# A change to a kernel

A Trainium2 kernel in Tile. Each change is traced through the code before it is run; then its result is given, and at the end why.

## The inputs

From the reference program:

~~~python
kernel_name = 'mk_prb_d1_jaxref_r4_b26716'
_drawn_inputs = setup_inputs
def setup_inputs(seed: int=0):
    np.random.seed(seed)
    _w = jnp.asarray
    def _L0_attn_setup():
        import jax, jax.numpy as jnp
        import numpy as np
        import math
        D_MODEL = 512
        NUM_HEADS = 16
        HEAD_DIM = D_MODEL // NUM_HEADS
        key = jax.random.key(seed)
        k_x, k_wqkv, k_bqkv, k_wo, k_bo = jax.random.split(key, 5)
        B, S = (2, 512)
        scale = 1.0 / math.sqrt(D_MODEL)
        return {'x': jax.random.normal(k_x, (B, S, D_MODEL), dtype=jnp.float32), 'w_qkv': jax.random.normal(k_wqkv, (3 * D_MODEL, D_MODEL), dtype=jnp.float32) * scale, 'b_qkv': jax.random.normal(k_bqkv, (3 * D_MODEL,), dtype=jnp.float32) * 0.01, 'w_out': jax.random.normal(k_wo, (D_MODEL, D_MODEL), dtype=jnp.float32) * scale, 'b_out': jax.random.normal(k_bo, (D_MODEL,), dtype=jnp.float32) * 0.01}
    _L0_attn_in = _L0_attn_setup()
    def _L0_ffn_setup():
        import jax, jax.numpy as jnp
        import numpy as np
        HIDDEN = 512
        INTER = 1408
        B, S = (2, 512)
        def _ternary(key, shape):
            return jax.random.randint(key, shape, -1, 2).astype(jnp.float32)
        key = jax.random.key(seed)
        ks = jax.random.split(key, 7)
        x = jax.random.normal(ks[0], (B, S, HIDDEN), dtype=jnp.float32)
        gate_w = _ternary(ks[1], (INTER, HIDDEN))
        up_w = _ternary(ks[2], (INTER, HIDDEN))
        down_w = _ternary(ks[3], (HIDDEN, INTER))
        gate_s = jax.random.uniform(ks[4], (INTER,), minval=0.01, maxval=0.1, dtype=jnp.float32)
        up_s = jax.random.uniform(ks[5], (INTER,), minval=0.01, maxval=0.1, dtype=jnp.float32)
        down_s = jax.random.uniform(ks[6], (HIDDEN,), minval=0.01, maxval=0.1, dtype=jnp.float32)
        return {'x': x, 'gate_w': gate_w, 'up_w': up_w, 'down_w': down_w, 'gate_s': gate_s, 'up_s': up_s, 'down_s': down_s}
    _L0_ffn_in = _L0_ffn_setup()
    _d = {'L0_attn_x': _L0_attn_in['x'], 'L0_attn_w_qkv': _L0_attn_in['w_qkv'], 'L0_attn_b_qkv': _L0_attn_in['b_qkv'], 'L0_attn_w_out': _L0_attn_in['w_out'], 'L0_attn_b_out': _L0_attn_in['b_out'], 'L0_ffn_gate_w': _L0_ffn_in['gate_w'], 'L0_ffn_up_w': _L0_ffn_in['up_w'], 'L0_ffn_down_w': _L0_ffn_in['down_w'], 'L0_ffn_gate_s': _L0_ffn_in['gate_s'], 'L0_ffn_up_s': _L0_ffn_in['up_s'], 'L0_ffn_down_s': _L0_ffn_in['down_s']}
    _x0 = _d['L0_attn_x']
    _d['L0_attn_x'] = jax.random.normal(jax.random.fold_in(jax.random.key(seed), 1), (16, 512, 512), dtype=_x0.dtype)
    del _x0
    return _d
def setup_inputs(seed=0):
    import zlib
    import numpy as np
    out = dict(_drawn_inputs(seed))
    spreads = {}
    factors = {'L0_attn_b_qkv': 8.0, 'L0_attn_b_out': 8.0}
    for name, (base, spread) in spreads.items():
        noise = np.random.default_rng([zlib.crc32(name.encode()), seed]).standard_normal(out[name].shape)
        drawn = base * np.exp(spread * noise) if base else spread * noise
        out[name] = jnp.asarray(drawn.astype(out[name].dtype))
    for name, factor in factors.items():
        out[name] = (out[name] * factor).astype(out[name].dtype)
    return out
~~~

## The kernel

This version passes the check below. Parts that the changes do not touch are left out, as marked.

~~~python
import math
from contextlib import ExitStack
import concourse.bass as bass
import concourse.tile as tile
from concourse import mybir
from concourse.masks import make_identity
from concourse._compat import with_exitstack
F16 = mybir.dt.float16
F32 = mybir.dt.float32
I32 = mybir.dt.int32
AF = mybir.ActivationFunctionType
ALU = mybir.AluOpType
AX = mybir.AxisListType
PSUM = bass.MemoryType.PSUM
NB, S, D = 16, 512, 512
H, HD = 16, 32
I = 1408
P = 128
KC = D // P
IC = I // P
NT = S // P
NG = H // 4
EPS = 1e-5
KROW = 99
def newton_rsqrt(nc, y, v, t):
    yi = y.bitcast(I32)
    nc.vector.tensor_scalar(yi, v.bitcast(I32), 1, None, ALU.logical_shift_right)
    nc.vector.tensor_scalar(yi, yi, -1, 0x5F3759DF, ALU.mult, ALU.add)
    for _ in range(3):
        nc.vector.scalar_tensor_tensor(t, v, -0.5, y, ALU.mult, ALU.mult)
        nc.vector.tensor_tensor(t, t, y, ALU.mult)
        nc.vector.scalar_tensor_tensor(y, t, 1.5, y, ALU.add, ALU.mult)
@with_exitstack
def fast_path(ctx, tc, good, x, wqkvT, bqk, bv, woT, bo, wgT, wuT, wdT, gs, us, dsc, out):
    nc = tc.nc
    pool = lambda name, **kw: ctx.enter_context(tc.tile_pool(name=name, bufs=1, **kw))
# ... lines 37 to 46 stand in the diff
    make_identity(nc, ident)
    ident16 = cp.tile([P, P], F16, name="ident16")
    nc.vector.tensor_copy(ident16, ident)
    sel = cp.tile([32, 4, P], F16, name="sel")
    sel16 = cp.tile([32, 16], F32, name="sel16")
    nc.vector.tensor_tensor(sel16, ident[0:32, 0:16], ident[0:32, 16:32], ALU.add)
    nc.vector.tensor_copy(
        sel.rearrange("p i (j d) -> p (i j) d", j=4), sel16.unsqueeze(2).to_broadcast([32, 16, 32])
    )
    mask = cp.tile([P, 512], mybir.dt.bfloat16, name="mask")
    nc.gpsimd.memset(mask, 0.0)
    nc.gpsimd.affine_select(
        mask[:, 384:512], mask[:, 384:512], [[-1, P]], ALU.is_ge, -1e30, base=0, channel_multiplier=1
    )
    bqk_c = cp.tile([P, 8], F32, name="bqk_c")
    nc.sync.dma_start(bqk_c, bqk)
    nc.vector.tensor_scalar(bqk_c[:, 0:4], bqk_c[:, 0:4], 16.0 / math.sqrt(HD), None, ALU.mult)
    nc.vector.tensor_scalar(bqk_c[:, 4:8], bqk_c[:, 4:8], 8.0, None, ALU.mult)
    bv_b = cp.tile([P, 512], F32, name="bv_b")
    nc.sync.dma_start(bv_b, bv.partition_broadcast(P))
    nc.vector.tensor_scalar(bv_b, bv_b, 32.0, None, ALU.mult)
    bo_b = cp.tile([P, 512], F32, name="bo_b")
    nc.sync.dma_start(bo_b, bo.partition_broadcast(P))
    ds_b = cp.tile([P, 512], F32, name="ds_b")
    nc.sync.dma_start(ds_b, dsc.partition_broadcast(P))
    flags = cp.tile([P, 48], F32, name="flags")
    vmin = cp.tile([P, NT], F32, name="vmin")
    nc.gpsimd.memset(vmin, 3e38)
    gsus = tmp32("gsus")
    gs_c, us_c = gsus[:, 0:IC], gsus[:, IC : 2 * IC]
    nc.sync.dma_start(gs_c, gs)
    nc.sync.dma_start(us_c, us)
    def absmax(col, src, axis=AX.X):
        nc.vector.tensor_reduce(flags[:, col : col + 1], src, axis, ALU.max, apply_absolute_value=True)
    absmax(42, bqk_c[:, 0:4])
    absmax(43, bqk_c[:, 4:8])
    absmax(44, bv_b)
    absmax(45, gs_c)
    absmax(46, us_c)
    gt_c = cp.tile([P, IC], F32, name="gt_c")
    nc.vector.tensor_scalar(gt_c, gs_c, 2.0 ** -11, None, ALU.mult)
    gu_c = cp.tile([P, IC], F32, name="gu_c")
    nc.vector.scalar_tensor_tensor(gu_c, gs_c, 2.0 ** -17, us_c, ALU.mult, ALU.mult)
    NS = 2
    QSt = [cp.tile([P, 4, 512], F16, name=f"QS{n}") for n in range(NS)]
    KSt = [cp.tile([P, 4, 512], F16, name=f"KS{n}") for n in range(NS)]
    for n in range(NS):
        nc.gpsimd.memset(KSt[n][96:99], 2.0 ** -9)
        nc.gpsimd.memset(KSt[n][96:98], 4.0)
        nc.gpsimd.memset(KSt[n][96:97], 8192.0)
    wq_h = cp.tile([P, KC, 3 * D], F16, name="wq_h")
    wq_l = cp.tile([P, KC, 3 * D], F16, name="wq_l")
    wo_h = cp.tile([P, KC, D], F16, name="wo_h")
    wo_l = cp.tile([P, KC, D], F16, name="wo_l")
    wg = cp.tile([P, KC, I], F16, name="wg")
    wu = cp.tile([P, KC, I], F16, name="wu")
    wd = cp.tile([P, IC, D], F16, name="wd")
    def load_split(src, h, l, name):
        n = src.shape[1]
        t = tmp32(name)
        nc.sync.dma_start(t[:, :n], src)
        nc.scalar.mul(h, t[:, :n], 256.0)
        nc.vector.scalar_tensor_tensor(l, t[:, :n], 256.0, h, ALU.mult, ALU.subtract)
    def load_exact(src, h, col, name):
        n = src.shape[1]
        t = tmp32(name)
        nc.sync.dma_start(t[:, :n], src)
        nc.scalar.copy(h, t[:, :n])
        nc.vector.scalar_tensor_tensor(
            t[:, :n], t[:, :n], 1.0, h, ALU.mult, ALU.not_equal, accum_out=flags[:, col : col + 1]
        )
    def load_wqkv(part):
        for kc in range(KC):
            load_split(
                wqkvT[kc * P : (kc + 1) * P, part * 512 : part * 512 + 512],
                wq_h[:, kc, part * 512 : part * 512 + 512],
                wq_l[:, kc, part * 512 : part * 512 + 512],
                f"wst_{part}_{kc}",
            )
    def load_wo():
        for kc in range(KC):
            load_split(woT[kc * P : (kc + 1) * P, :], wo_h[:, kc, :], wo_l[:, kc, :], f"wo_{kc}")
    def load_gu(c0):
        c1 = min(c0 + 512, I)
        for kc in range(KC):
            load_exact(wgT[kc * P : (kc + 1) * P, c0:c1], wg[:, kc, c0:c1], 3 * kc + c0 // 512, f"wg_{kc}_{c0}")
            load_exact(wuT[kc * P : (kc + 1) * P, c0:c1], wu[:, kc, c0:c1], 12 + 3 * kc + c0 // 512, f"wu_{kc}_{c0}")
# ... lines 134 to 191 stand in the diff
        for which in (0, 1):
            h, l = st[b].pop(("qk", g, which))
# ... lines 194 to 394 stand in the diff
        m = cp.tile([48, 1], F32, name="flag_max")
        nc.vector.tensor_reduce(m, ps[:48, :P], AX.X, ALU.max)
        ps1 = mm("flagR")
        nc.tensor.transpose(ps1[:1, :48], m, ident[:48, :48])
        lim = tmp32("limits")[:1, :144].rearrange("o (k n) -> o k n", k=3)
        lo, hi, ok = lim[:, 0, :], lim[:, 1, :], lim[:, 2, :]
        nc.gpsimd.memset(lo, -3e38)
        nc.gpsimd.memset(lo[:, 38:42], 4.0)
        nc.gpsimd.memset(lo[:, 45:47], 2.0 ** -6)
        nc.gpsimd.memset(hi, 0.0)
        nc.gpsimd.memset(hi[:, 35:38], 1.0)
        nc.gpsimd.memset(hi[:, 38:42], 256.0)
        nc.gpsimd.memset(hi[:, 42:43], 64 * 16.0 / math.sqrt(HD))
        nc.gpsimd.memset(hi[:, 43:44], 64 * 8.0)
        nc.gpsimd.memset(hi[:, 44:45], 64 * 32.0)
        nc.gpsimd.memset(hi[:, 45:47], 0.12)
        nc.gpsimd.memset(hi[:, 47:48], -(2.0 ** -40))
        nc.vector.tensor_tensor(lo, ps1[:1, :48], lo, ALU.is_ge)
        nc.vector.tensor_tensor(hi, ps1[:1, :48], hi, ALU.is_le)
        nc.vector.tensor_tensor(ok, lo, hi, ALU.mult)
# ... lines 415 to 495 stand in the diff
    pool = lambda name, n, **kw: ctx.enter_context(tc.tile_pool(name=name, bufs=n, **kw))
    cp, wk, tp = pool("g_const", 1), pool("g_work", 1), pool("g_tmp", 2)
    pp = pool("g_psum", 2, space=PSUM)
    mm = lambda name: pp.tile([P, 512], F32, tag="mm", name=name)
    ident = cp.tile([P, P], F32, name="g_ident")
    make_identity(nc, ident)
    mask = cp.tile([P, 512], F32, name="g_mask")
    nc.gpsimd.memset(mask, 0.0)
    nc.gpsimd.affine_select(
        mask[:, 384:512], mask[:, 384:512], [[-1, P]], ALU.is_ge, -3e38, base=0, channel_multiplier=1
    )
    wq_s = cp.tile([P, KC, 3 * D], F32, name="g_wq")
    wo_s = cp.tile([P, KC, D], F32, name="g_wo")
    wg_s = cp.tile([P, KC, I], F32, name="g_wg")
    wu_s = cp.tile([P, KC, I], F32, name="g_wu")
    wd_s = cp.tile([P, IC, D], F32, name="g_wd")
    for dst, src in ((wq_s, wqkvT), (wo_s, woT), (wg_s, wgT), (wu_s, wuT), (wd_s, wdT)):
        nc.sync.dma_start(dst, src.rearrange("(k p) f -> p k f", p=P))
    b_c = cp.tile([P, 8], F32, name="g_bqk")
    gs_c = cp.tile([P, IC], F32, name="g_gs")
    us_c = cp.tile([P, IC], F32, name="g_us")
    for dst, src in ((b_c, bqk), (gs_c, gs), (us_c, us)):
        nc.sync.dma_start(dst, src)
    bv_b = cp.tile([P, 512], F32, name="g_bv")
    bo_b = cp.tile([P, 512], F32, name="g_bo")
    ds_b = cp.tile([P, 512], F32, name="g_ds")
    for dst, src in ((bv_b, bv), (bo_b, bo), (ds_b, dsc)):
        nc.sync.dma_start(dst, src.partition_broadcast(P))
    with tc.For_i(0, NB, 1) as b:
        xT = wk.tile([P, KC, 512], F32, name="g_xT")
        qk = wk.tile([P, 8, 512], F32, name="g_qk")
        v = wk.tile([P, NT, 512], F32, name="g_v")
        o = wk.tile([P, KC, 512], F32, name="g_o")
        hd = wk.tile([P, IC, 512], F32, name="g_hd")
        for tb in range(NT):
            xc = tp.tile([P, 512], F32, name=f"g_x{tb}", tag="t")
            nc.sync.dma_start(xc, x[bass.ds(b, 1), tb * P : (tb + 1) * P, :].rearrange("o p f -> (o p) f"))
            bs = tp.tile([P, 6], F32, name=f"g_bs{tb}", tag="bs")
            mv = tp.tile([P, 2], F32, name=f"g_mv{tb}", tag="mv")
            r = tp.tile([P, 3], F32, name=f"g_r{tb}", tag="r")
            nc.vector.bn_stats(bs, xc)
            nc.vector.bn_aggr(mv, bs)
            nc.vector.tensor_scalar(r[:, 0:1], mv[:, 1:2], EPS, None, ALU.add)
            newton_rsqrt(nc, r[:, 1:2], r[:, 0:1], r[:, 2:3])
            nc.vector.tensor_scalar(xc, xc, mv[:, 0:1], r[:, 1:2], ALU.subtract, ALU.mult)
            ps = mm(f"g_tr{tb}")
            for kc in range(KC):
                nc.tensor.transpose(ps[:, kc * P : (kc + 1) * P], xc[:, kc * P : (kc + 1) * P], ident)
            nc.scalar.copy(
                xT[:, :, tb * P : (tb + 1) * P], ps.rearrange("p (k n) -> p k n", k=KC)
            )
        for c in range(8):
            ps = mm(f"g_qk{c}")
            for kc in range(KC):
                nc.tensor.matmul(
                    ps, wq_s[:, kc, c * P : (c + 1) * P], xT[:, kc, :], start=(kc == 0), stop=(kc == KC - 1)
                )
            nc.scalar.activation(qk[:, c, :], ps, AF.Identity, bias=b_c[:, c : c + 1])
        for tb in range(NT):
            ps = mm(f"g_v{tb}")
            for kc in range(KC):
                nc.tensor.matmul(
                    ps,
                    xT[:, kc, tb * P : (tb + 1) * P],
                    wq_s[:, kc, 2 * D : 3 * D],
                    start=(kc == 0),
                    stop=(kc == KC - 1),
                )
            nc.vector.tensor_tensor(v[:, tb, :], ps, bv_b, ALU.add)
        for c in range(KC):
            av = pp.tile([P, 512], F32, tag="av", name=f"g_av{c}")
            for j in range(4):
                rows = slice(32 * j, 32 * j + 32)
                for i in range(NT):
                    n = (i + 1) * P
                    tag = f"{c}_{j}_{i}"
                    ps = mm(f"g_s{tag}")
# ... lines 573 to 580 left out
                    sc = tp.tile([P, 512], F32, tag="t", name=f"g_sc{tag}")
                    m = tp.tile([P, 2], F32, tag="m", name=f"g_m{tag}")
                    nc.vector.scalar_tensor_tensor(
                        sc[:, :n], ps[:, :n], 1.0 / math.sqrt(HD), mask[:, 512 - n :], ALU.mult, ALU.add
# ... lines 585 to 608 left out
        for ic in range(IC):
            pss = []
# ... lines 611 to 623 left out
        for tb in range(NT):
# ... lines 625 to 632 left out
            xr = tp.tile([P, 512], F32, tag="pT", name=f"g_xr{tb}")
# ... lines 634 to 650 left out
def kernel(**inputs):
# ... lines 652 to 677 left out
    for (name, v) in feeds:
        v = np.ascontiguousarray(v)
        arrays["in_" + name] = v
        aps.append(nc.dram_tensor("in_" + name, v.shape, mybir.dt.from_np(v.dtype), kind="ExternalInput").ap())
    o = nc.dram_tensor("out_0", (NB, S, D), F32, kind="ExternalOutput").ap()
    with tile.TileContext(nc, schedule_with_timeline_sim=True) as tc:
        _program(tc, dict(zip((n for n, _ in feeds), aps)), o)
    r = run_bass_kernel_spmd(nc, [arrays], core_ids=[0])
    return r.results[0]["out_0"]
~~~

## The check

Each version is built for the chip and then run in the instruction-level simulator with its race detector on. The run must end, and the outputs must be finite and agree with the reference within bounds. A version can fail by a data race, a semaphore race, a deadlock, NaN or inf, wrong values, a read of memory that it has not written, or a refusal by the build. The simulator fills memory that was never written with NaN and refuses most reads of bytes that still belong to an earlier tile. Tile gives a tile its slot at its first write; tiles of one tag take their slots in the order in which the code first writes them, while other ready work may be reordered; a deadlock over slots is found when the kernel is built. The race detector takes semaphore waits and drains, with what follows from them, as order. Queue order serves between TensorE's matmuls and transposes, except in the row-tile case below; on another engine it does not order a compute instruction's write after an earlier compute instruction's read, whatever the distance. It also counts as data races, when nothing orders them, two engines on one PSUM bank and 32-partition quadrant, reads included; two matmuls from different row tiles of one tiling mode into one bank and quadrant; and two Pool instructions in which different Q7 cores both read or both write the same 16 partitions, the cores being counted from each operand's start partition. A wait on an engine's compute instruction covers its earlier compute instructions. Most reads of SBUF or PSUM bytes last written under another tensor's name are refused, padding included.

## Change 1, to the kernel above

~~~diff
--- before.py
+++ after.py
@@ -37,10 +37,10 @@
     cp = pool("const")
     wk = pool("work")
     pp = pool("psum", space=PSUM)
-    def tmp32(name):
-        return wk.tile([P, 512], F32, tag="tmp32", name=name, bufs=8)
+    def tmp32(name, tag="tmp32", bufs=4):
+        return wk.tile([P, 512], F32, tag=tag, name=name, bufs=bufs)
     def tmp16(name):
-        return wk.tile([P, 512], F16, tag="tmp16", name=name, bufs=5)
+        return wk.tile([P, 512], F16, tag="tmp16", name=name, bufs=4)
     def mm(name, dt=F32):
         return pp.tile([P, 512], dt, tag="mm", name=name, bufs=3)
     ident = cp.tile([P, P], F32, name="ident")
@@ -134,58 +134,105 @@
     def load_wd():
         for ic in range(IC):
             load_exact(wdT[ic * P : (ic + 1) * P, :], wd[:, ic, :], 24 + ic, f"wd_{ic}")
-    st = {}
-    def ln_stats(b):
-        xs = []
-        mv = wk.tile([P, NT, 2], F32, tag="mv", name=f"mv_{b}", bufs=2)
-        bs = wk.tile([P, NT, 6], F32, tag="bs", name=f"bs_{b}", bufs=1)
+    events = []
+    def at(when, fn, *a):
+        events.append((when, len(events), fn, a))
+    class Fill:
+        def __init__(self):
+            self.items, self.total = [], 0.0
+        def pe(self, dur, fn, *a):
+            self.items.append((dur, fn, a))
+            self.total += dur
+        def after(self, lag, fn, *a):
+            self.items.append((None, fn, a, lag))
+        def place(self, t0, length):
+            t, k = t0, length / max(self.total, 1e-9)
+            for it in self.items:
+                if it[0] is None:
+                    at(t + it[3], it[1], *it[2])
+                else:
+                    at(t, it[1], *it[2])
+                    t += it[0] * k
+    def mm_group(f, ps, ops, piece=4):
+        n = len(ops)
+        def run(k0, k1):
+            for k in range(k0, k1):
+                l, r = ops[k]()
+                nc.tensor.matmul(ps(), l, r, start=(k == 0), stop=(k == n - 1))
+        for k0 in range(0, n, piece):
+            k1 = min(k0 + piece, n)
+            f.pe(0.2135 * (k1 - k0), run, k0, k1)
+    class Lazy:
+        def __init__(self, make):
+            self.make, self.t = make, None
+        def __call__(self):
+            if self.t is None:
+                self.t = self.make()
+            return self.t
+    st = [dict() for _ in range(NB)]
+    grp = {}
+    def ln_load(b):
+        s = st[b]
+        s["xs"] = []
         for tb in range(NT):
             xc = wk.tile([P, 512], F32, tag="xc", name=f"xc_{b}_{tb}", bufs=4)
             nc.sync.dma_start(xc, x[b, tb * P : (tb + 1) * P, :])
-            nc.vector.bn_stats(bs[:, tb, :], xc)
-            nc.vector.bn_aggr(mv[:, tb, :], bs[:, tb, :])
-            xs.append(xc)
-        sm = lambda n, dt=F32: wk.tile([P, NT], dt, tag="ln_" + n, name=f"ln_{n}_{b}", bufs=2)
-        v, y, t = sm("v"), sm("y"), sm("t")
-        nc.vector.tensor_scalar(v, mv[:, :, 1], EPS, 2.0 ** -20, ALU.add, ALU.mult)
-        nc.vector.tensor_tensor(vmin, vmin, mv[:, :, 1], ALU.min)
+            s["xs"].append(xc)
+        s["mv"] = wk.tile([P, NT, 2], F32, tag="mv", name=f"mv_{b}", bufs=2)
+        s["bs"] = wk.tile([P, NT, 6], F32, tag="bs", name=f"bs_{b}", bufs=1)
+    def ln_stat(b, tb):
+        s = st[b]
+        nc.vector.bn_stats(s["bs"][:, tb, :], s["xs"][tb])
+        nc.vector.bn_aggr(s["mv"][:, tb, :], s["bs"][:, tb, :])
+    def ln_rstd(b):
+        s = st[b]
+        v, y, t = (wk.tile([P, NT], F32, tag="ln_" + n, name=f"ln_{n}_{b}", bufs=1) for n in "vyt")
+        nc.vector.tensor_scalar(v, s["mv"][:, :, 1], EPS, 2.0 ** -20, ALU.add, ALU.mult)
+        nc.vector.tensor_tensor(vmin, vmin, s["mv"][:, :, 1], ALU.min)
         newton_rsqrt(nc, y, v, t)
-        for tb in range(NT):
-            nc.vector.tensor_scalar(
-                xs[tb], xs[tb], mv[:, tb, 0:1], y[:, tb : tb + 1], ALU.subtract, ALU.mult
-            )
-        st[b] = dict(xs=xs)
-        st[b]["xh"] = wk.tile([P, KC, 512], F16, tag="xh", name=f"xh_{b}", bufs=2)
-        st[b]["xl"] = wk.tile([P, KC, 512], F16, tag="xl", name=f"xl_{b}", bufs=2)
-    def ln_tr(b, kc):
-        s = st[b]
-        ps = mm(f"lnT_{b}_{kc}")
-        for tb in range(NT):
-            nc.tensor.transpose(
-                ps[:, tb * P : (tb + 1) * P], s["xs"][tb][:, kc * P : (kc + 1) * P], ident
-            )
-        nc.scalar.copy(s["xh"][:, kc, :], ps)
-        nc.vector.tensor_tensor(s["xl"][:, kc, :], ps, s["xh"][:, kc, :], ALU.subtract)
-    def qk_proj(b, g, which):
+        s["rstd"] = y
+    def ln_norm(b, tb):
+        s = st[b]
+        xc = s["xs"][tb]
+        nc.vector.tensor_scalar(
+            xc, xc, s["mv"][:, tb, 0:1], s["rstd"][:, tb : tb + 1], ALU.subtract, ALU.mult
+        )
+    def ln_tr(f, b, kc):
+        s = st[b]
+        ps = Lazy(lambda: mm(f"lnT_{b}_{kc}"))
+        def tr():
+            if kc == 0:
+                s["xh"] = wk.tile([P, KC, 512], F16, tag="xh", name=f"xh_{b}", bufs=2)
+                s["xl"] = wk.tile([P, KC, 512], F16, tag="xl", name=f"xl_{b}", bufs=2)
+            for tb in range(NT):
+                nc.tensor.transpose(
+                    ps()[:, tb * P : (tb + 1) * P], s["xs"][tb][:, kc * P : (kc + 1) * P], ident
+                )
+        f.pe(0.45, tr)
+        f.after(0.3, lambda: nc.scalar.copy(s["xh"][:, kc, :], ps()))
+        f.after(1.0, lambda: nc.vector.tensor_tensor(s["xl"][:, kc, :], ps(), s["xh"][:, kc, :], ALU.subtract))
+    def qk_proj(f, b, g, which):
         s = st[b]
         off = which * 512 + g * P
-        ps = mm(f"qk_{b}_{g}_{which}")
-        n = 0
-        for w, xx in ((wq_h, "xh"), (wq_h, "xl"), (wq_l, "xh")):
-            for kc in range(KC):
-                nc.tensor.matmul(
-                    ps, w[:, kc, off : off + P], s[xx][:, kc, :], start=(n == 0), stop=(n == 11)
-                )
-                n += 1
-        t = tmp32(f"qkt_{b}_{g}_{which}")
+        nm = f"{b}_{g}_{which}"
+        ps = Lazy(lambda: mm("qk_" + nm))
+        t = Lazy(lambda: tmp32("qkt_" + nm))
+        h = Lazy(lambda: tmp16("qkh_" + nm))
+        l = Lazy(lambda: tmp16("qkl_" + nm))
+        mm_group(
+            f,
+            ps,
+            [
+                (lambda w=w, xx=xx, kc=kc: (w[:, kc, off : off + P], s[xx][:, kc, :]))
+                for w, xx in ((wq_h, "xh"), (wq_h, "xl"), (wq_l, "xh"))
+                for kc in range(KC)
+            ],
+        )
         sc = 2.0 ** -14 / math.sqrt(HD) if which == 0 else 2.0 ** -15
-        nc.scalar.activation(
-            t, ps, AF.Identity, bias=bqk_c[:, 4 * which + g : 4 * which + g + 1], scale=sc
-        )
-        h = tmp16(f"qkh_{b}_{g}_{which}")
-        l = tmp16(f"qkl_{b}_{g}_{which}")
-        nc.vector.tensor_copy(h, t)
-        nc.gpsimd.tensor_tensor(l, t, h, ALU.subtract)
+        bias = bqk_c[:, 4 * which + g : 4 * which + g + 1]
+        f.after(0.3, lambda: nc.scalar.activation(t(), ps(), AF.Identity, bias=bias, scale=sc))
+        f.after(1.2, lambda: nc.vector.tensor_copy(h(), t()))
+        f.after(1.8, lambda: nc.gpsimd.tensor_tensor(l(), t(), h(), ALU.subtract))
         s[("qk", g, which)] = (h, l)
     def qk_place(b, g):
         slot = (b * NG + g) % NS
@@ -194,201 +241,242 @@
             dst = (QSt if which == 0 else KSt)[slot]
             order = (h, h, l) if which == 0 else (h, l, h)
             for r, src in enumerate(order):
-                nc.sync.dma_start(dst[32 * r : 32 * r + 32], src)
-    def v_proj(b, tb):
-        s = st[b]
+                nc.sync.dma_start(dst[32 * r : 32 * r + 32], src())
+    def v_proj(f, b, tb):
+        s = st[b]
+        ps = Lazy(lambda: mm(f"v_{b}_{tb}"))
+        t = Lazy(lambda: tmp32(f"vt_{b}_{tb}"))
         if tb == 0:
-            s["vh"] = wk.tile([P, NT, 512], F16, tag="vh", name=f"vh_{b}", bufs=2)
-            s["vl"] = wk.tile([P, NT, 512], F16, tag="vl", name=f"vl_{b}", bufs=2)
-        ps = mm(f"v_{b}_{tb}")
-        n = 0
-        for xx, w in (("xh", wq_h), ("xh", wq_l), ("xl", wq_h)):
-            for kc in range(KC):
-                nc.tensor.matmul(
-                    ps,
-                    s[xx][:, kc, tb * P : (tb + 1) * P],
-                    w[:, kc, 1024:1536],
-                    start=(n == 0),
-                    stop=(n == 11),
-                )
-                n += 1
-        t = tmp32(f"vt_{b}_{tb}")
-        nc.vector.scalar_tensor_tensor(t, ps, 2.0 ** -13, bv_b, ALU.mult, ALU.add)
-        nc.vector.tensor_copy(s["vh"][:, tb, :], t)
-        nc.gpsimd.tensor_tensor(s["vl"][:, tb, :], t, s["vh"][:, tb, :], ALU.subtract)
-    sm_ = {}
-    def s1_step(b, g, j, i):
-        key = (b, g)
+            s["vh"] = Lazy(lambda: wk.tile([P, NT, 512], F16, tag="vh", name=f"vh_{b}", bufs=2))
+            s["vl"] = Lazy(lambda: wk.tile([P, NT, 512], F16, tag="vl", name=f"vl_{b}", bufs=2))
+        mm_group(
+            f,
+            ps,
+            [
+                (lambda w=w, xx=xx, kc=kc: (s[xx][:, kc, tb * P : (tb + 1) * P], w[:, kc, 1024:1536]))
+                for xx, w in (("xh", wq_h), ("xh", wq_l), ("xl", wq_h))
+                for kc in range(KC)
+            ],
+        )
+        def cast():
+            nc.vector.scalar_tensor_tensor(t(), ps(), 2.0 ** -13, bv_b, ALU.mult, ALU.add)
+            nc.vector.tensor_copy(s["vh"]()[:, tb, :], t())
+        f.after(0.3, cast)
+        f.after(
+            1.5, lambda: nc.gpsimd.tensor_tensor(s["vl"]()[:, tb, :], t(), s["vh"]()[:, tb, :], ALU.subtract)
+        )
+    def s1_step(when, b, g, j, i):
         slot = (b * NG + g) % NS
-        if key not in sm_:
-            sm_[key] = dict(
-                negm=wk.tile([P, 16], F32, tag="negm", name=f"negm_{b}_{g}", bufs=2),
-                den=wk.tile([P, 16], F32, tag="den", name=f"den_{b}_{g}", bufs=2),
-            )
         c = j * 4 + i
         n = (i + 1) * P
-        ps = pp.tile([P, 512], F32, tag="s1", name=f"s1_{b}_{g}_{j}_{i}", bufs=2)
-        nc.tensor.matmul(
-            ps[:, :n],
-            QSt[slot][0:96, j, i * P : (i + 1) * P],
-            KSt[slot][0:96, j, 0:n],
-            start=True,
-            stop=True,
-        )
-        negm, den = sm_[key]["negm"], sm_[key]["den"]
-        nc.vector.tensor_tensor_reduce(
-            ps[:, :n], ps[:, :n], mask[:, 512 - n :], -(2.0 ** -7), 3e38, ALU.add, ALU.min, negm[:, c : c + 1]
-        )
-        nc.scalar.activation(
-            ps[:, :n], ps[:, :n], AF.Exp, bias=negm[:, c : c + 1], scale=-1.0, accum_out=den[:, c : c + 1]
-        )
-    def s1_fin(b, g):
-        slot = (b * NG + g) % NS
-        d = sm_[(b, g)]
-        negm, den = d["negm"], d["den"]
-        pc = wk.tile([P, 80], F16, tag="pc", name=f"pc_{b}_{g}", bufs=2)
-        r1 = wk.tile([P, 16], F32, tag="r1", name=f"r1_{b}_{g}", bufs=1)
-        r2 = wk.tile([P, 16], F32, tag="r2", name=f"r2_{b}_{g}", bufs=1)
-        nc.vector.tensor_scalar(pc[:, 32:48], negm, 2.0 ** -6, None, ALU.mult)
-        nc.vector.scalar_tensor_tensor(r1, pc[:, 32:48], -64.0, negm, ALU.mult, ALU.add)
-        nc.vector.tensor_scalar(pc[:, 48:64], r1, 32.0, None, ALU.mult)
-        nc.vector.scalar_tensor_tensor(r2, pc[:, 48:64], -(2.0 ** -5), r1, ALU.mult, ALU.add)
-        nc.vector.tensor_scalar(pc[:, 64:80], r2, 2.0 ** 16, None, ALU.mult)
-        rd = wk.tile([P, 16], F32, tag="rd", name=f"rd_{b}_{g}", bufs=1)
-        nc.vector.reciprocal(
-            rd.rearrange("p (i j) -> p j i", i=4), den.rearrange("p (j i) -> p j i", i=4)
-        )
-        nc.vector.tensor_scalar(pc[:, 0:16], rd, 512.0, None, ALU.mult)
-        nc.vector.scalar_tensor_tensor(pc[:, 16:32], rd, 512.0, pc[:, 0:16], ALU.mult, ALU.subtract)
-        ps = mm(f"mT_{b}_{g}", F16)
-        nc.tensor.transpose(ps[:80, :P], pc, ident16)
-        mT = wk.tile([80, P], F16, tag="mT", name=f"mTs_{b}_{g}", bufs=2)
-        nc.vector.tensor_copy(mT, ps[:80, :P])
-        nc.sync.dma_start(QSt[slot][96:99].rearrange("p j (i c) -> p (j i) c", i=4), mT[32:80])
-        d["rT"] = mT[0:32]
-    def s2_step(b, g, kb, js):
-        d = sm_[(b, g)]
-        slot = (b * NG + g) % NS
-        n = S - kb * P
-        w = n * len(js)
-        ps = pp.tile([P, 512], F32, tag="s2", name=f"s2_{b}_{g}_{kb}_{js[0]}", bufs=2)
-        for u, j in enumerate(js):
+        ps = Lazy(lambda: pp.tile([P, 512], F32, tag="s1", name=f"s1_{b}_{g}_{j}_{i}", bufs=2))
+        d = grp[(b, g)]
+        def score():
             nc.tensor.matmul(
-                ps[:, u * n : (u + 1) * n],
-                KSt[slot][0:KROW, j, kb * P : (kb + 1) * P],
-                QSt[slot][0:KROW, j, kb * P : 512],
+                ps()[:, :n],
+                QSt[slot][0:96, j, i * P : (i + 1) * P],
+                KSt[slot][0:96, j, 0:n],
                 start=True,
                 stop=True,
             )
-        p32 = tmp32(f"p_{b}_{g}_{kb}_{js[0]}")
-        nc.scalar.activation(p32[:, :w], ps[:, :w], AF.Exp, scale=2.0 ** -7)
-        dg = p32[:, :w].rearrange("p (u n) -> p u n", n=n)[:, :, 0:P]
-        nc.gpsimd.affine_select(
-            dg, dg, [[0, len(js)], [1, P]], ALU.is_ge, 0.0, base=0, channel_multiplier=-1
-        )
-        ph = wk.tile([P, 512], F16, tag="ph", name=f"ph_{b}_{g}_{kb}_{js[0]}", bufs=7)
-        pl = wk.tile([P, 512], F16, tag="pl", name=f"pl_{b}_{g}_{kb}_{js[0]}", bufs=7)
-        nc.scalar.mul(ph[:, :w], p32[:, :w], 2.0 ** 15)
-        nc.vector.scalar_tensor_tensor(pl[:, :w], p32[:, :w], 2.0 ** 15, ph[:, :w], ALU.mult, ALU.subtract)
+        def rowmax():
+            nc.vector.tensor_tensor_reduce(
+                ps()[:, :n], ps()[:, :n], mask[:, 512 - n :], -(2.0 ** -7), 3e38, ALU.add, ALU.min,
+                d["negm"]()[:, c : c + 1],
+            )
+        def rowsum():
+            nc.scalar.activation(
+                ps()[:, :n], ps()[:, :n], AF.Exp, bias=d["negm"]()[:, c : c + 1], scale=-1.0,
+                accum_out=d["den"]()[:, c : c + 1],
+            )
+        at(when, score)
+        at(when + 0.35, rowmax)
+        at(when + 0.55 + 0.15 + 0.001 * n, rowsum)
+    def s1_fin(when, b, g):
+        slot = (b * NG + g) % NS
+        d = grp[(b, g)]
+        nm = f"{b}_{g}"
+        pc = Lazy(lambda: wk.tile([P, 80], F16, tag="pc", name="pc_" + nm, bufs=1))
+        ps = Lazy(lambda: pp.tile([P, 512], F16, tag="s2", name="mT_" + nm, bufs=2))
+        mT = Lazy(lambda: wk.tile([80, P], F16, tag="mT", name="mTs_" + nm, bufs=2))
+        def pieces():
+            p, negm, den = pc(), d["negm"](), d["den"]()
+            r1 = wk.tile([P, 16], F32, tag="r1", name="r1_" + nm, bufs=1)
+            r2 = wk.tile([P, 16], F32, tag="r2", name="r2_" + nm, bufs=1)
+            rd = wk.tile([P, 16], F32, tag="rd", name="rd_" + nm, bufs=1)
+            nc.vector.tensor_scalar(p[:, 32:48], negm, 2.0 ** -6, None, ALU.mult)
+            nc.vector.scalar_tensor_tensor(r1, p[:, 32:48], -64.0, negm, ALU.mult, ALU.add)
+            nc.vector.tensor_scalar(p[:, 48:64], r1, 32.0, None, ALU.mult)
+            nc.vector.scalar_tensor_tensor(r2, p[:, 48:64], -(2.0 ** -5), r1, ALU.mult, ALU.add)
+            nc.vector.tensor_scalar(p[:, 64:80], r2, 2.0 ** 16, None, ALU.mult)
+            nc.vector.reciprocal(
+                rd.rearrange("p (i j) -> p j i", i=4), den.rearrange("p (j i) -> p j i", i=4)
+            )
+            nc.vector.tensor_scalar(p[:, 0:16], rd, 512.0, None, ALU.mult)
+            nc.vector.scalar_tensor_tensor(p[:, 16:32], rd, 512.0, p[:, 0:16], ALU.mult, ALU.subtract)
+        def place():
+            nc.vector.tensor_copy(mT(), ps()[:80, :P])
+            nc.sync.dma_start(QSt[slot][96:99].rearrange("p j (i c) -> p (j i) c", i=4), mT()[32:80])
+            d["rT"] = mT()[0:32]
+        at(when, pieces)
+        at(when + 1.2, lambda: nc.tensor.transpose(ps()[:80, :P], pc(), ident16))
+        at(when + 1.5, place)
+    def s2_step(when, b, g, kb, js):
+        d = grp[(b, g)]
+        slot = (b * NG + g) % NS
+        nm = f"{b}_{g}_{kb}_{js[0]}"
+        n = S - kb * P
+        w = n * len(js)
+        ps = Lazy(lambda: pp.tile([P, 512], F32, tag="s2", name="s2_" + nm, bufs=2))
+        p32 = Lazy(lambda: tmp32("p_" + nm, "p32", 3))
+        ph = Lazy(lambda: wk.tile([P, 512], F16, tag="ph", name="ph_" + nm, bufs=7))
+        pl = Lazy(lambda: wk.tile([P, 512], F16, tag="pl", name="pl_" + nm, bufs=7))
+        def score():
+            for u, j in enumerate(js):
+                nc.tensor.matmul(
+                    ps()[:, u * n : (u + 1) * n],
+                    KSt[slot][0:KROW, j, kb * P : (kb + 1) * P],
+                    QSt[slot][0:KROW, j, kb * P : 512],
+                    start=True,
+                    stop=True,
+                )
+        def causal():
+            dg = p32()[:, :w].rearrange("p (u n) -> p u n", n=n)[:, :, 0:P]
+            nc.gpsimd.affine_select(
+                dg, dg, [[0, len(js)], [1, P]], ALU.is_ge, 0.0, base=0, channel_multiplier=-1
+            )
+        at(when, score)
+        at(when + 0.35, lambda: nc.scalar.activation(p32()[:, :w], ps()[:, :w], AF.Exp, scale=2.0 ** -7))
+        at(when + 0.95, causal)
+        at(when + 1.5, lambda: nc.scalar.mul(ph()[:, :w], p32()[:, :w], 2.0 ** 15))
+        at(
+            when + 2.1,
+            lambda: nc.vector.scalar_tensor_tensor(
+                pl()[:, :w], p32()[:, :w], 2.0 ** 15, ph()[:, :w], ALU.mult, ALU.subtract
+            ),
+        )
         for u, j in enumerate(js):
-            d[("p", kb, j)] = (ph[:, u * n : (u + 1) * n], pl[:, u * n : (u + 1) * n])
-    def av_step(b, g, kb):
-        d = sm_[(b, g)]
-        s = st[b]
-        if kb == 0:
-            d["av"] = pp.tile([P, 512], F32, tag="av", name=f"av_{b}_{g}", bufs=1)
-        av = d["av"]
-        for ps_i, (vn, pi) in enumerate((("vh", 0), ("vl", 0), ("vh", 1))):
+            d[("p", kb, j)] = tuple(
+                (lambda z=z, u=u: z()[:, u * n : (u + 1) * n]) for z in (ph, pl)
+            )
+    def av_step(when, b, g, kb):
+        d = grp[(b, g)]
+        def run(ps_i, vn, pi):
             for j in range(4):
                 f = g * P + j * 32
                 nc.tensor.matmul(
-                    av[j * 32 : (j + 1) * 32, kb * P : 512],
-                    s[vn][:, kb, f : f + 32],
-                    d[("p", kb, j)][pi],
+                    d["av"]()[j * 32 : (j + 1) * 32, kb * P : 512],
+                    st[b][vn]()[:, kb, f : f + 32],
+                    d[("p", kb, j)][pi](),
                     start=(kb == 0 and ps_i == 0),
                     stop=(kb == 3 and ps_i == 2),
                     skip_group_check=True,
                 )
-    def av_fin(b, g):
-        d = sm_.pop((b, g))
-        s = st[b]
-        R = mm(f"R_{b}_{g}")
-        for i in range(4):
-            nc.tensor.matmul(R[:, i * P : (i + 1) * P], sel[:, i, :], d["rT"], start=True, stop=True)
-        r = tmp32(f"Rs_{b}_{g}")
-        nc.scalar.copy(r, R)
-        nc.vector.scalar_tensor_tensor(r, d["av"], 2.0 ** -24, r, ALU.mult, ALU.mult)
-        oh = wk.tile([P, 512], F16, tag="oh", name=f"oh_{b}_{g}", bufs=4)
-        ol = wk.tile([P, 512], F16, tag="ol", name=f"ol_{b}_{g}", bufs=4)
-        nc.scalar.copy(oh, r)
-        nc.gpsimd.tensor_tensor(ol, r, oh, ALU.subtract)
-        s.setdefault("o", []).append((oh, ol))
-    def ffn_chunk(b, ic):
-        s = st[b]
-        pss = []
-        for w, nm in ((wg, "g"), (wu, "u")):
-            ps = mm(f"{nm}_{b}_{ic}")
-            n = 0
-            for kc in range(KC):
-                for xx in ("xh", "xl"):
-                    nc.tensor.matmul(
-                        ps, w[:, kc, ic * P : (ic + 1) * P], s[xx][:, kc, :], start=(n == 0), stop=(n == 7)
-                    )
-                    n += 1
-            pss.append(ps)
-        t = tmp32(f"ft_{b}_{ic}")
-        nc.scalar.activation(t, pss[0], AF.Tanh, scale=gt_c[:, ic : ic + 1])
-        nc.vector.scalar_tensor_tensor(t, t, 1.0, pss[0], ALU.add, ALU.mult)
-        nc.vector.scalar_tensor_tensor(t, pss[1], gu_c[:, ic : ic + 1], t, ALU.mult, ALU.mult)
-        hh = wk.tile([P, 512], F16, tag="hh", name=f"hh_{b}_{ic}", bufs=11)
-        hl = wk.tile([P, 512], F16, tag="hl", name=f"hl_{b}_{ic}", bufs=11)
-        nc.scalar.copy(hh, t)
-        nc.gpsimd.tensor_tensor(hl, t, hh, ALU.subtract)
-        s.setdefault("hd", []).append((hh, hl))
-    def down_tile(b, tb):
-        s = st[b]
-        ps = mm(f"dn_{b}_{tb}")
-        n = 0
-        for ic in range(IC):
-            for u in range(2):
-                nc.tensor.matmul(
-                    ps, s["hd"][ic][u][:, tb * P : (tb + 1) * P], wd[:, ic, :], start=(n == 0), stop=(n == 2 * IC - 1)
-                )
-                n += 1
-        xr = wk.tile([P, 512], F32, tag="xr", name=f"xr_{b}_{tb}", bufs=1)
-        nc.sync.dma_start(xr, x[b, tb * P : (tb + 1) * P, :])
-        nc.gpsimd.tensor_tensor(xr, xr, bo_b, ALU.add)
-        y = wk.tile([P, 512], F32, tag="y", name=f"y_{b}_{tb}", bufs=4)
-        nc.vector.scalar_tensor_tensor(y, ps, 2.0 ** -4, ds_b, ALU.mult, ALU.mult)
-        nc.gpsimd.tensor_tensor(y, y, xr, ALU.add)
-        s.setdefault("y", []).append(y)
-    def out_tile(b, tb):
-        s = st[b]
-        ps = mm(f"op_{b}_{tb}")
-        n = 0
-        for g in range(NG):
-            oh, ol = s["o"][g]
-            for o, w in ((oh, wo_h), (oh, wo_l), (ol, wo_h)):
-                nc.tensor.matmul(ps, o[:, tb * P : (tb + 1) * P], w[:, g, :], start=(n == 0), stop=(n == 11))
-                n += 1
-        y = s["y"][tb]
-        nc.vector.scalar_tensor_tensor(y, ps, 2.0 ** -13, y, ALU.mult, ALU.add)
-        nc.sync.dma_start(out[b, tb * P : (tb + 1) * P, :], y)
-        if tb == NT - 1:
-            st.pop(b)
-    def merge(a, f):
-        ev = [((k + 0.5) / len(a), 0, fn) for k, fn in enumerate(a)]
-        ev += [((k + 0.5) / len(f), 1, fn) for k, fn in enumerate(f)]
-        for _, _, fn in sorted(ev, key=lambda e: (e[0], e[1])):
-            fn()
+        for ps_i, (vn, pi) in enumerate((("vh", 0), ("vl", 0), ("vh", 1))):
+            at(when + 0.3 * ps_i, run, ps_i, vn, pi)
+    def av_fin(when, b, g):
+        d = grp[(b, g)]
+        nm = f"{b}_{g}"
+        R = Lazy(lambda: pp.tile([P, 512], F32, tag="s2", name="R_" + nm, bufs=2))
+        r = Lazy(lambda: tmp32("Rs_" + nm, "r32", 1))
+        oh = Lazy(lambda: wk.tile([P, 512], F16, tag="oh", name="oh_" + nm, bufs=5))
+        ol = Lazy(lambda: wk.tile([P, 512], F16, tag="ol", name="ol_" + nm, bufs=5))
+        def spread():
+            for i in range(4):
+                nc.tensor.matmul(R()[:, i * P : (i + 1) * P], sel[:, i, :], d["rT"], start=True, stop=True)
+        at(when - 1.3, spread)
+        at(when - 0.9, lambda: nc.scalar.copy(r(), R()))
+        at(
+            when + 0.3,
+            lambda: nc.vector.scalar_tensor_tensor(r(), d["av"](), 2.0 ** -24, r(), ALU.mult, ALU.mult),
+        )
+        at(when + 1.2, lambda: nc.scalar.copy(oh(), r()))
+        at(when + 1.9, lambda: nc.gpsimd.tensor_tensor(ol(), r(), oh(), ALU.subtract))
+        st[b][("o", g)] = (oh, ol)
+    def ffn_chunk(f, b, ic):
+        s = st[b]
+        nm = f"{b}_{ic}"
+        pg = Lazy(lambda: mm("g_" + nm))
+        pu = Lazy(lambda: mm("u_" + nm))
+        t = Lazy(lambda: tmp32("ft_" + nm))
+        hh = Lazy(lambda: wk.tile([P, 512], F16, tag="hh", name="hh_" + nm, bufs=11))
+        hl = Lazy(lambda: wk.tile([P, 512], F16, tag="hl", name="hl_" + nm, bufs=11))
+        s[("hd", ic)] = (hh, hl)
+        ops = lambda w: [
+            (lambda xx=xx, kc=kc: (w[:, kc, ic * P : (ic + 1) * P], s[xx][:, kc, :]))
+            for kc in range(KC)
+            for xx in ("xh", "xl")
+        ]
+        mm_group(f, pg, ops(wg))
+        f.after(0.3, lambda: nc.scalar.activation(t(), pg(), AF.Tanh, scale=gt_c[:, ic : ic + 1]))
+        f.after(1.1, lambda: nc.vector.scalar_tensor_tensor(t(), t(), 1.0, pg(), ALU.add, ALU.mult))
+        mm_group(f, pu, ops(wu))
+        f.after(
+            0.3,
+            lambda: nc.vector.scalar_tensor_tensor(t(), pu(), gu_c[:, ic : ic + 1], t(), ALU.mult, ALU.mult),
+        )
+        f.after(1.2, lambda: nc.scalar.copy(hh(), t()))
+        f.after(2.0, lambda: nc.gpsimd.tensor_tensor(hl(), t(), hh(), ALU.subtract))
+    def down_tile(f, b, tb):
+        s = st[b]
+        ps = Lazy(lambda: mm(f"dn_{b}_{tb}"))
+        xr = Lazy(lambda: wk.tile([P, 512], F32, tag="xr", name=f"xr_{b}_{tb}", bufs=1))
+        y = Lazy(lambda: wk.tile([P, 512], F32, tag="y", name=f"y_{b}_{tb}", bufs=4))
+        s[("y", tb)] = y
+        f.after(0.0, lambda: nc.sync.dma_start(xr(), x[b, tb * P : (tb + 1) * P, :]))
+        f.after(2.5, lambda: nc.gpsimd.tensor_tensor(xr(), xr(), bo_b, ALU.add))
+        mm_group(
+            f,
+            ps,
+            [
+                (lambda ic=ic, u=u: (s[("hd", ic)][u]()[:, tb * P : (tb + 1) * P], wd[:, ic, :]))
+                for ic in range(IC)
+                for u in range(2)
+            ],
+        )
+        f.after(
+            0.3, lambda: nc.vector.scalar_tensor_tensor(y(), ps(), 2.0 ** -4, ds_b, ALU.mult, ALU.mult)
+        )
+        f.after(1.1, lambda: nc.gpsimd.tensor_tensor(y(), y(), xr(), ALU.add))
+    def out_tile(f, b, tb):
+        s = st[b]
+        ps = Lazy(lambda: mm(f"op_{b}_{tb}"))
+        mm_group(
+            f,
+            ps,
+            [
+                (lambda g=g, u=u, w=w: (s[("o", g)][u]()[:, tb * P : (tb + 1) * P], w[:, g, :]))
+                for g in range(NG)
+                for u, w in ((0, wo_h), (0, wo_l), (1, wo_h))
+            ],
+        )
+        f.after(
+            0.3,
+            lambda: nc.vector.scalar_tensor_tensor(
+                s[("y", tb)](), ps(), 2.0 ** -13, s[("y", tb)](), ALU.mult, ALU.add
+            ),
+        )
+        f.after(1.2, lambda: nc.sync.dma_start(out[b, tb * P : (tb + 1) * P, :], s[("y", tb)]()))
+    ranges = cp.tile([P, 44], F32, name="ranges")
+    rng_src = [(wq_h, kc, 512 * k) for k in range(3) for kc in range(KC)]
+    rng_src += [(wo_h, kc, 0) for kc in range(KC)]
+    rng_cols = {38: (0, 4), 39: (4, 8), 40: (8, 12), 41: (12, 16)}
+    for col, w in ((35, wg), (36, wu), (37, wd)):
+        k0 = len(rng_src)
+        if w is wd:
+            rng_src += [(w, ic, 0) for ic in range(IC)]
+        else:
+            rng_src += [(w, kc, c0) for kc in range(KC) for c0 in (0, 704)]
+        rng_cols[col] = (k0, len(rng_src))
     def weight_range(k):
-        if k < 3:
-            absmax(38 + k, wq_h[:, :, 512 * k : 512 * k + 512], AX.XY)
-        elif k == 3:
-            absmax(41, wo_h, AX.XY)
-        else:
-            absmax(31 + k, (wg, wu, wd)[k - 4], AX.XY)
+        w, a, c0 = rng_src[k]
+        n = 704 if (w is wg or w is wu) else 512
+        nc.vector.tensor_reduce(
+            ranges[:, k : k + 1], w[:, a, c0 : c0 + n], AX.X, ALU.max, apply_absolute_value=True
+        )
     def count_good():
+        for col, (k0, k1) in rng_cols.items():
+            nc.vector.tensor_reduce(flags[:, col : col + 1], ranges[:, k0:k1], AX.X, ALU.max)
         nc.vector.tensor_reduce(flags[:, 47:48], vmin, AX.X, ALU.min, negate=True)
         ps = mm("flagT")
         nc.tensor.transpose(ps[:48, :P], flags, ident)
@@ -415,81 +503,109 @@
         nc.vector.tensor_reduce(lo[:, 0:1], ok, AX.X, ALU.add)
         nc.vector.tensor_copy(good, lo[:, 0:1])
     NSLOT = NB * NG
-    L = lambda fn, *a: (lambda: fn(*a))
-    def s1_list(s):
+    start = 0.0
+    load_wqkv(0)
+    load_wqkv(1)
+    def attention_slot(s, t0, T):
+        if s + 1 < NSLOT:
+            b, g = divmod(s + 1, NG)
+            grp[(b, g)] = dict(
+                negm=Lazy(lambda: wk.tile([P, 16], F32, tag="negm", name=f"negm_{b}_{g}", bufs=2)),
+                den=Lazy(lambda: wk.tile([P, 16], F32, tag="den", name=f"den_{b}_{g}", bufs=2)),
+                av=Lazy(lambda: pp.tile([P, 512], F32, tag="av", name=f"av_{b}_{g}", bufs=1)),
+            )
+            for k in range(16):
+                s1_step(t0 + T * 0.84 * k / 16, b, g, k // 4, k % 4)
+            s1_fin(t0 + T * 0.84 + 1.2, b, g)
+        if s >= 0:
+            b, g = divmod(s, NG)
+            t = t0 + 2.0
+            dt = T * 0.80 / 11
+            for kb in range(4):
+                per = (1, 1, 2, 4)[kb]
+                for j in range(0, 4, per):
+                    s2_step(t, b, g, kb, tuple(range(j, j + per)))
+                    t += dt
+                av_step(t - dt + 3.4, b, g, kb)
+            av_fin(t - dt + 4.7, b, g)
+            if s + 2 < NSLOT:
+                at(t - dt + 0.6, qk_place, *divmod(s + 2, NG))
+    def fillers(s):
+        f = Fill()
         b, g = divmod(s, NG)
-        r = [L(s1_step, b, g, j, i) for j in range(4) for i in range(4)]
-        return r + [L(s1_fin, b, g)]
-    def s2_list(s):
-        b, g = divmod(s, NG)
-        r = []
-        for kb in range(4):
-            per = (1, 1, 2, 4)[kb]
-            r += [L(s2_step, b, g, kb, tuple(range(j, j + per))) for j in range(0, 4, per)]
-            if kb:
-                r.append(L(av_step, b, g, kb - 1))
-        return r + [L(av_step, b, g, 3), L(av_fin, b, g)]
-    def qk_list(s):
-        b, g = divmod(s, NG)
-        return [L(qk_proj, b, g, 0), L(qk_proj, b, g, 1)]
-    def fillers(s):
-        b, g = divmod(s, NG)
-        r = []
         if s + 2 < NSLOT:
-            r += qk_list(s + 2)
-        if g == 0:
-            if b > 0:
-                r += [L(out_tile, b - 1, tb) for tb in range(NT)]
-            if b + 1 < NB:
-                r.append(L(ln_stats, b + 1))
-        r += [L(ffn_chunk, b, ic) for ic in ((0, 1, 2), (3, 4, 5, 6, 7), (8, 9, 10), ())[g]]
+            for which in (0, 1):
+                qk_proj(f, *divmod(s + 2, NG), which)
+        if g == 1 and b > 0:
+            for tb in range(NT):
+                out_tile(f, b - 1, tb)
+        for ic in (range(6), range(6, 8), range(8, IC), ())[g]:
+            ffn_chunk(f, b, ic)
         if b + 1 < NB:
             if g == 1:
-                r += [L(ln_tr, b + 1, kc) for kc in range(KC)]
+                for kc in range(KC):
+                    ln_tr(f, b + 1, kc)
             if g == 2:
-                r += [L(v_proj, b + 1, tb) for tb in (0, 1)]
-            if g == 3:
-                r += [L(v_proj, b + 1, tb) for tb in (2, 3)]
-        r += [L(down_tile, b, tb) for tb in ((), (), (0,), (1, 2, 3))[g]]
-        if 4 <= s < 11:
-            r.append(L(weight_range, s - 4))
+                for tb in range(NT):
+                    v_proj(f, b + 1, tb)
+        if g == 3:
+            for tb in range(NT):
+                down_tile(f, b, tb)
+        return f
+    ln_load(0)
+    for tb in range(NT):
+        ln_stat(0, tb)
+    ln_rstd(0)
+    for tb in range(NT):
+        ln_norm(0, tb)
+    f = Fill()
+    for kc in range(KC):
+        ln_tr(f, 0, kc)
+    for s in (0, 1):
+        for which in (0, 1):
+            qk_proj(f, 0, s, which)
+        f.after(3.5, qk_place, 0, s)
+    f.place(-30.0, 14.0)
+    at(-25.0, load_wqkv, 2)
+    f = Fill()
+    for tb in range(NT):
+        v_proj(f, 0, tb)
+    f.place(-16.0, 15.0)
+    for k, c0 in enumerate((0, 512, 1024)):
+        at(-15.9 + 4 * k, load_gu, c0)
+    at(0.0, load_wd)
+    at(5.0, load_wo)
+    attention_slot(-1, -16.0, 16.0)
+    events.sort(key=lambda e: e[:2])
+    for _, _, fn, a in events:
+        fn(*a)
+    del events[:]
+    for s in range(NSLOT):
+        b, g = divmod(s, NG)
+        f = fillers(s)
+        T = f.total + 7.4
+        attention_slot(s, start, T)
+        f.place(start, T)
+        if g == 0 and b + 1 < NB:
+            at(start, ln_load, b + 1)
+            for tb in range(NT):
+                at(start + 8 + 4 * tb, ln_stat, b + 1, tb)
+            at(start + 24, ln_rstd, b + 1)
+            for tb in range(NT):
+                at(start + 26 + 2 * tb, ln_norm, b + 1, tb)
+        if s >= 8 and s - 8 < len(rng_src):
+            at(start + 0.5 * T, weight_range, s - 8)
         if s == NSLOT - 2:
-            r.append(count_good)
-        return r
-    ln_stats(0)
-    load_wqkv(0)
-    load_wqkv(1)
-    for kc in range(KC):
-        ln_tr(0, kc)
-    load_wqkv(2)
-    for s in (0, 1):
-        for fn in qk_list(s):
-            fn()
-        qk_place(0, s)
-    for c0 in (0, 512, 1024):
-        load_gu(c0)
+            at(start, count_good)
+        start += T
+    f = Fill()
     for tb in range(NT):
-        v_proj(0, tb)
-    load_wd()
-    load_wo()
-    for fn in s1_list(0):
-        fn()
-    for s in range(NSLOT):
-        a1 = s2_list(s)
-        a2 = s1_list(s + 1) if s + 1 < NSLOT else []
-        att = []
-        n = max(len(a1), len(a2))
-        i1 = i2 = 0
-        for k in range(n):
-            while i2 < len(a2) * (k + 1) / n:
-                att.append(a2[i2]); i2 += 1
-            while i1 < len(a1) * (k + 1) / n:
-                att.append(a1[i1]); i1 += 1
-        merge(att, fillers(s))
-        if s + 2 < NSLOT:
-            qk_place(*divmod(s + 2, NG))
-    for tb in range(NT):
-        out_tile(NB - 1, tb)
+        out_tile(f, NB - 1, tb)
+    f.place(start + 3.0, 12.0)
+    events.sort(key=lambda e: e[:2])
+    with tc.manual_schedule():
+        for _, _, fn, a in events:
+            fn(*a)
 @with_exitstack
 def general_path(ctx, tc, x, wqkvT, bqk, bv, woT, bo, wgT, wuT, wdT, gs, us, dsc, out):
     nc = tc.nc
~~~

### Trace

1. Hunks, in order.
   - `tmp32` goes from 8 to 4 buffers and takes a tag; `tmp16` goes from 5 to 4.
   - Direct emission becomes timed `events`; `Fill`, `mm_group` and `Lazy` are new.
   - LayerNorm is split into load, stat, rstd and norm; the `ln_` tags and `pc` drop to 1 buffer.
   - Probabilities get tag `p32` (3), the output scale gets `r32` (1), and `oh`/`ol` go to 5. `mT` and `R` move from PSUM tag `mm` to `s2`.
   - `weight_range` writes 43 columns of `ranges`, folded in `count_good`.
   - Slots 0..63 are laid on a time line, sorted, and emitted under `tc.manual_schedule()`.

2. Space, per partition, padded to 32 B.
   - Constants: 9408 small, 16384 QS/KS, 24576 wq, 8192 wo, 22528 wg/wu, 11264 wd, 32 flag_max, 192 ranges = 92576.
   - Work: tmp32 8192, tmp16 4096, mv/bs/ln 256, xc 8192, xh/xl 16384, vh/vl 16384, negm/den 256, pc 160, r1/r2/rd 192, mT 512, ph/pl 14336, oh/ol 10240, hh/hl 22528, xr 2048, y 8192, p32 6144, r32 2048 = 120160.
   - Sum 212736, against about 208 KiB in the Trainium skill's SBUF page. It fits by about 100 bytes; a tile for `good` in unprinted lines could take some.
   - PSUM: mm 3 + s1 2 + s2 2 + av 1 = 8 banks, exactly full.

3. Are late-bound closures wrong? In `attention_slot` the lambdas for `negm`, `den` and `av` use `b, g`, which `b, g = divmod(s, NG)` rebinds later in the same call. Group 1's tile is therefore named `negm_0_0`, the name group 0 already used in slot -1. The dictionary key `grp[(b, g)]` was evaluated early, so each group still owns its own tile object and only the label repeats. Default names repeat for loop tiles anyway, so a repeated label alone is not a shared tile. The loops in `mm_group` lists bind their own variables, as in `w=w, xx=xx, kc=kc`; `s2_step` binds `z=z, u=u`. Those are sound.

4. Prologue order. `f.place(-30.0, 14.0)`: total 12.05, k = 1.162.
   - lnT0 is last read at 0.523+1.0 = 1.523 after the start and lnT3 is first written at 1.569, so three `mm` banks suffice.
   - Projections end at -24.93, -21.95, -18.98 and -16.0. `qk_place(0,0)` is at -18.45, and the fifth `tmp16` tile is first written at -17.78. Four buffers hold.
   - s1 for group 0 starts at -16, after that placement. Its last rowsum is at -2.19, before `pieces` at -1.36.
   - `load_wqkv(2)` at -25 precedes the v projection from -16.

5. Slot lengths. g=0: 25.6+7.4 = 33.0. g=1: 24.0+7.4 = 31.4. g=3: 23.9+7.4 = 31.3. The shortest is s=62: 10.25+7.4 = 17.65, with dt = 1.28.
   - s1: spacing .93 at s=62, life up to 1.21, two banks: reuse at 1.85.
   - p32: life 0.35 to 2.1; the fourth comes at 3dt+0.35 = 4.2.
   - ph/pl: tile 7 at 7dt+1.5 needs kb 0's readers at 3dt+4.0; 4dt = 5.1 exceeds 2.5.
   - s2: scores live 0.35, mT 0.3, R 0.4. R comes 3.4 after the last score; with T near 26.5, R meets mT, which makes two, never three.
   - av: last read at 7+.727T, next write at T+5.4+3dt. Ordered.

6. Rows read before being written?
   - s2 of group s reads `QSt[slot][0:KROW]`; rows 96:99 are written by `place` at .84T+2.7 of the slot before (17.5 against 19.65 at the shortest).
   - `qk_place(s+2)` is emitted at 2.6+.727T, after the last s2 score at 2+.727T and before the next slot's s1.
   - `d["rT"]` is set by that same `place`, before `spread`.
   - At s=62 the last chunk's `hl` falls 2.0 into slot 63, and `down_tile` reads ic=10 at about 5.9.
   - The closing `out_tile` begins at start+3.0; `ol` of (15,3) comes at about start+1.45.

7. Long-lived tags. The fifth `oh`, (b+1,0), is written at .727·33+7.9 = 31.9. The sixth, in g=1 at 30.7, comes after `out_tile(b)`, which ends near 20. `y`, `xh`, `vh`, `xc` and `hh` are each last read at least part of a slot before reuse.

8. `xr`, one buffer. `f.after(0.0, ... dma_start(xr(), ...))` for tb+1 falls at tb's matmul end, yet `nc.gpsimd.tensor_tensor(y(), y(), xr(), ALU.add)` for tb falls at that end +1.1. The new tile's first write is thus emitted before the old tile's last read. Is there a cycle? The DMA sits on the SP queue; the reader is on Pool, and needs DVE's `y` at +0.3, itself needing only finished matmuls. Pool's own add of the new `xr` is emitted at +2.5, behind the reader. Any DMA held behind it, such as `qk_place` or `place`, has consumers in the next slot's scores, not in the 1.1 before the reader. With order kept per engine there is no circle: SP waits, Pool goes on. Only a builder insisting on one global order would stop here; the printed lines do not show how `manual_schedule` treats this.

9. `count_good` at s=62 shares its time with the slot's first events. Open `mm` tiles are u_15_7 (read at +0.3) and g_15_8; flagT takes the third bank. flagR then needs flagT's bank, whose only reader, the reduce into `m`, is already emitted. Allocation from a free pool serves this; strict rotation would not.

10. Values. `rng_src` has 12+4+8+8+11 = 43 entries, done at s = 8..50, before s=62. Column ranges (0,4) to (32,43) cover flags 35..41; 704·2 = 1408 covers I. Flag columns 0..34 and 42..46 keep their writers and 47 is written in `count_good`. Matmul start/stop remain first and last of each group; pieces interleave only with other banks. `av` still starts at kb=0, ps_i=0 over all columns, and the kb runs stay ordered since dt exceeds 0.6. Apart from the weight ranges, operands and engines are unchanged.

11. Weighing. No wrong value, unwritten read or race was found. The riskiest access is the `xr` DMA of step 8, closed by its reader depending on nothing behind that DMA. The possible failure is a slot deadlock at build, with the margin of about 100 bytes second. A pass is the more likely forecast.

Verdict before the run: it passes the check (chance of passing: 73 in 100).

### Result

The version read memory that it had not written, or went out of bounds.

~~~text
RuntimeError: Attempt to read data for sbuf tensor xh_0_198 (id: 50) accessed memory that's uninitialized
~~~

## Trying a fix

The message names xh_0, the half-precision xh of batch 0; 198 and id 50 are likely only labels. In the prologue's Fill, k = 14/12.048 = 1.162, so the four transposes end at -27.908. The first projection piece stands there and reads xh for kc = 0..3, but `f.after(0.3, ...)` puts the copy into kc = 3 at -27.608. The matmul is emitted with no earlier write to wait for. The next piece, at -26.916, likewise precedes the xl write at -26.908. Slot g = 2 repeats the xh slip: its first piece stands at the slot's start, the copy 0.3 later. The change's lags set this off. Writes must be emitted before any later piece; putting both inside `tr` covers every batch without depending on lags or on float ties.

~~~diff
--- before.py
+++ after.py
@@ -209,7 +209,7 @@
                     ps()[:, tb * P : (tb + 1) * P], s["xs"][tb][:, kc * P : (kc + 1) * P], ident
                 )
+            nc.scalar.copy(s["xh"][:, kc, :], ps())
+            nc.vector.tensor_tensor(s["xl"][:, kc, :], ps(), s["xh"][:, kc, :], ALU.subtract)
         f.pe(0.45, tr)
-        f.after(0.3, lambda: nc.scalar.copy(s["xh"][:, kc, :], ps()))
-        f.after(1.0, lambda: nc.vector.tensor_tensor(s["xl"][:, kc, :], ps(), s["xh"][:, kc, :], ALU.subtract))
     def qk_proj(f, b, g, which):
         s = st[b]
~~~

Every projection piece now follows the writes of all four xh and xl chunks, in the prologue and at each g = 2 boundary, so Tile sees the dependencies. No tile or byte is added, and each lnT bank's last read comes earlier in the order. The other lags were recounted: scores, probabilities, vh/vl, hh/hl and oh/ol are written before their readers. The build already passed, so a hidden value fault or race is the main remaining risk; a pass is likely. Chance of passing: 86 in 100.

The patched version passed the check.

The run confirms that the reads of `xh_0` now follow their writes; the patched version was not run on a chip. The patch cures the fault. It gives up the separate lags of the copy and subtraction in `ln_tr`; the transposes' `mm_group` readers keep their times. Delaying the readers past the lags, in the prologue and at slot g = 2, would be another place. The failing run stopped at the prologue, so the slot fault was not shown alone.

## Why change 1 failed

The code sorts events by time and emits them in that order, and Tile takes dependencies from emission order, so a read emitted ahead of its write does not wait for that write. Before the change `ln_tr` emitted its copy and subtraction before returning, so every projection came later. A chip would be harmed too: the matmul has no wait on the copy and would multiply leftover SBUF contents.

The trace in hindsight. Steps 4 and 6 went wrong by what they left out, and step 11 built on them. Step 4 computed k = 1.162 and the times of the `lnT` banks and of the projections' ends, yet used them only for `mm` and `tmp16` buffers and for the later placements. It never asked whether a projection placed after the transposes also follows their evacuation. `place` advances `t` only by `it[0] * k` and puts an `after` item at `t + it[3]`, so the next `pe` item precedes it whenever the lag is above zero.

Step 6 asked the right question, but only for operands such as `QSt`, `rT`, `hl` and `ol`, never for `xh` or `xl`. Step 7 treated `xh` for reuse alone. The closing claim in step 11 that no unwritten read was found therefore had no test behind it for `xh` and `xl`.

The `xr` order doubted in step 8 is no fault: its lines and the full `tc.manual_schedule()` remain in the patched version, which passed. The margin of about 100 bytes in step 2 and the bank order of step 9 did not stop it either.

To carry over. When direct emission is replaced by events sorted on estimated times, compare each consumer's emission time with the delayed write of its operand, wherever the two lie, the prologue and slot boundaries included, since a read emitted first does not wait for that write.
